# A change to a kernel

A Trainium2 kernel in raw Bass. Each change is traced through the code before it is run; then its result is given, and at the end why.

## The inputs

From the reference program:

~~~python
kernel_name = 'mk_flamingo_gated_d2_seqx_r4_5f97be'
~~~

The reference program's inputs, by name, type and shape:

~~~text
x: float32 [1, 2048, 256]
ctx_2048: float32 [1, 1601, 512]
mask_BxS2_if0: int32 [1, 1601]
g_xattn: float32 [2]
g_ffn: float32 [2]
L0_xattn_W_in: float32 [256, 256]
L0_xattn_b_in: float32 [256]
L0_xattn_g_res: float32 [256]
L0_xattn_g_init: float32 [512]
L0_ffn_base_w: float32 [256, 256]
L0_ffn_base_b: float32 [256]
L0_ffn_lora_A: float32 [256, 8]
L0_ffn_lora_B: float32 [8, 8, 256]
L0_ffn_router_w: float32 [8, 256]
L0_ffn_router_b: float32 [8]
L1_xattn_w_qkv: float32 [768, 256]
L1_xattn_w_proj: float32 [256, 256]
L1_xattn_b_proj: float32 [256]
L1_ffn_expert_weights: float32 [2048, 2]
L1_ffn_expert_indices: int32 [2048, 2]
L1_ffn_w1_A: float32 [512, 256]
L1_ffn_w1_B: float32 [512, 1024]
L1_ffn_w2_A: float32 [512, 1024]
L1_ffn_w2_B: float32 [512, 256]
~~~

## The kernel

This version passes the check below. Parts that the changes do not touch are left out, as marked.

~~~python
import math
from contextlib import ExitStack
import numpy as np
import concourse.bass as bass
from concourse import mybir
F32 = mybir.dt.float32
BF16 = mybir.dt.bfloat16
I32 = mybir.dt.int32
U32 = mybir.dt.uint32
ALU = mybir.AluOpType
ACT = mybir.ActivationFunctionType
AX = mybir.AxisListType.X
P = 128
T, C = 2048, 256
CC = C // P
NT = T // P
U = 4
NC = 1601
CT = -(-NC // P)
TAIL = NC - (CT - 1) * P
HEADS, D = 16, 16
G = 4
NG = HEADS // G
QB = 512
NQ = T // QB
KEYS = T + NC
KT = NT + CT
KPAD = KT * P
CH = 512
# ... lines 30 to 33 left out
SR = SLOTS * D
E, RK, FF = 8, 64, 1024
NF = FF // P
NP = E // 2
R8 = 8
LN_EPS = 1e-5
PR = 3
# ... lines 41 to 47 left out
def build(nc, a, out):
# ... lines 49 to 55 left out
    with ctx:
        def sb(name, shape, dtype=F32, stack=ctx):
            return stack.enter_context(nc.sbuf_tensor(name, shape, dtype))
        def sem(name):
            return ctx.enter_context(nc.semaphore(name))
        sc_ps = [ctx.enter_context(nc.psum_tensor(f"sc_ps{i}", [P, 2, 512], F32)) for i in range(2)]
        pv_ps = ctx.enter_context(nc.psum_tensor("pv_ps", [P, 512], F32))
        mx_ps = [ctx.enter_context(nc.psum_tensor(f"mx_ps{i}", [P, 512], F32)) for i in range(3)]
        tr_ps = mx_ps[2]
        out_bank = [sc_ps[0][:, 0, :], sc_ps[0][:, 1, :], sc_ps[1][:, 0, :], sc_ps[1][:, 1, :]]
        tr_bank = [pv_ps[:, :], mx_ps[0][:, :], mx_ps[1][:, :], tr_ps[:, :]]
        X = sb("X", [P, NT, C])
        cst = sb("cst", [P, C_IOTA])
        ident, tri, ones = cst[:, C_ID:C_ID + P], cst[:, C_TRI:C_TRI + P], cst[:, C_ONE:C_ONE + P]
# ... lines 70 to 77 left out
        rstd = sb("rstd", [P, NT])
        rstd2 = sb("rstd2", [P, NT])
        xs = [sb(f"xs{u}", [P, C]) for u in range(U)]
        hT = [sb(f"hT{u}", [P, CC, P]) for u in range(U)]
# ... lines 82 to 84 left out
        w_pr = sb("w_pr", [P, CC, C])
        b_pr = sb("b_pr", [P, C])
        attn = sb("attn", [P, NT, C])
        values = ExitStack()
        V = sb("V", [P, KT, C], F32, values)
# ... lines 90 to 100 left out
        ph = {}
# ... lines 102 to 104 left out
        lg_ready, ex_ready, m64_ready, m64_tr, m64_ev, lora_mm = (sem(n) for n in (
            "lg_ready", "ex_ready", "m64_ready", "m64_tr", "m64_ev", "lora_mm"))
        c_p0, c_r1, c_p1, c_p2, qk_out = (sem(n) for n in ("c_p0", "c_r1", "c_p1", "c_p2", "qk_out"))
# ... lines 108 to 114 left out
        moe_w_in, tok_in, f_xs, f_tr, f_hT, s1_mm, u_ev, s2_mm, gelu_done, s3_mm, z_ready, y_mm, y_done, y_out = (
            sem(n) for n in ("moe_w_in", "tok_in", "f_xs", "f_tr", "f_hT", "s1_mm", "u_ev", "s2_mm",
                             "gelu_done", "s3_mm", "z_ready", "y_mm", "y_done", "y_out"))
        cb_base = None
        early = ExitStack()
        w_in = sb("w_in", [P, CC, C], F32, early)
        w_b0 = sb("w_b0", [P, CC, C + 2 * R8], F32, early)
        w_qkv = sb("w_qkv", [P, CC, 3 * C], F32, early)
        w_lb = sb("w_lb", [RK, C], F32, early)
        b_in, b_b0 = sb("b_in", [P, C], F32, early), sb("b_b0", [P, C], F32, early)
        b_rt = sb("b_rt", [P, R8], F32, early)
        g_ini = sb("g_ini", [P, C], F32, early)
        g_res = sb("g_res", [P, CC], F32, early)
# ... lines 128 to 141 left out
        lg = [sb(f"lg{u}", [P, R8], F32, early) for u in range(U)]
        lmx = [sb(f"lmx{u}", [P, 1], F32, early) for u in range(U)]
        ex = [sb(f"ex{u}", [P, R8], F32, early) for u in range(U)]
        esum = [sb(f"esum{u}", [P, 1], F32, early) for u in range(U)]
        gate = [sb(f"gate{u}", [P, R8], BF16, early) for u in range(U)]
        m64 = [sb(f"m64{u}", [P, 2 * R8, R8], F32, early) for u in range(U)]
        m64T = [sb(f"m64T{u}", [RK, P], F32, early) for u in range(U)]
        later = ExitStack()
        PB = sb("PB", [P, 3, 4, T], BF16, later)
        CP = sb("CP", [P, 3, CC, CT * P], BF16, later)
        GB = sb("GB", [P, NT, C], F32, later)
        rest = [sb(f"rest{u}", [P, 4 * P], F32, later) for u in range(U)]
# ... lines 154 to 156 left out
        UU = sb("UU", [P, CT, C], F32, early)
        sb("to_PB_end", [P, 3 * 4 * T // 2 - T - 2 * CT * C], F32, early)
        HOT = sb("HOT", [P, CT, T], BF16, early)
# ... lines 160 to 162 left out
        KX = sb("KX", [P, G, KEYS], BF16, att)
        Vg = sb("Vg", [P, KT, G, 2 * D], F32, att)
        QS = [sb(f"QS{i}", [P, G, QB], BF16, att) for i in range(NQ)]
        PX = [sb(f"PX{i}", [P, G, QB], F32, att) for i in range(PR)]
# ... lines 167 to 170 left out
        mrow = sb("mrow", [3 * G, QB], BF16, att)
        oT = sb("oT", [P, QB], F32, att)
        rcp = sb("rcp", [P, 4, G], F32, att)
        att.close()
        values.close()
        moe = ExitStack()
        w1a = sb("w1a", [P, CC, E * RK], F32, moe)
        w1b = sb("w1b", [P, E, FF], F32, moe)
        w2a = sb("w2a", [P, NF, E, RK], F32, moe)
        w2b = sb("w2b", [P, NP, C], F32, moe)
# ... lines 181 to 187 stand in the diff
        CB1 = sb("CB1", [P, QB], F32, moe)
        Z = sb("Z", [P, NP, QB], F32, moe)
        moe.close()
        block = ctx.enter_context(nc.Block())
        EXP0, PV0 = 2, 3
        def step_of(kt, i):
            if kt >= PR:
                return KT * i + kt - PR
            return KT * (i - 1) + max(k for k in range(KT) if k % PR == kt % PR)
        M_OPS = 4 * G * NCH
        LEAD = 4
        def m_ops(kt):
            at = range(M_OPS * (kt + LEAD) // KT, M_OPS * (kt + 1 + LEAD) // KT)
            return [(1 + n // M_OPS, n % M_OPS) for n in at]
        TURN = KT - LEAD
        ring = []
        for qb in range(NQ):
            for kt in range(KT):
                ring += [("m", qb, kt, k) for k in range(len(m_ops(kt)))]
                ring += [("out", qb, 2, 0)] * (kt == 2) + [("turn", qb, TURN, 0)] * (kt == TURN)
# ... lines 208 to 211 left out
        def taken(g, last_use):
# ... lines 213 to 215 left out
            if kind == "m":
                ahead, n = m_ops(kt)[k]
                if known and not 0 <= i + ahead < NG * NQ:
                    return None
                return mx_red, (i + ahead) * M_OPS + n + 1
# ... lines 221 to 223 left out
        def wait_ring(pe, g, use):
            at = ring_at[use] - 3
            while at > -len(ring):
                before = ring[at]
                got = before and taken(g if at >= 0 else g - 1, before)
                if got:
# ... lines 230 to 237 stand in the diff
            sp.dma_start(mask_i[:, :], a["mask"]).then_inc(mask_in, 16)
            sp.dma_start(iota[:, :], a["consts"][:, C_IOTA:C_ALL]).then_inc(consts_in, 16)
            full = (CT - 1) * P
            sp.dma_start(CK[:, 0:CT - 1, :], a["ctx"][0:full, 0:C].rearrange("(j p) c -> p j c", p=P)).then_inc(ck_in, 16)
            sp.dma_start(V[:, NT:KT - 1, :], a["ctx"][0:full, C:2 * C].rearrange("(j p) c -> p j c", p=P)).then_inc(cv_in, 16)
            sp.wait_ge(pads_zero, 1)
            sp.dma_start(CK[0:TAIL, CT - 1, :], a["ctx"][full:NC, 0:C]).then_inc(ck_in, 16)
            sp.dma_start(V[0:TAIL, KT - 1, :], a["ctx"][full:NC, C:2 * C]).then_inc(cv_in, 16)
# ... lines 246 to 249 left out
            for s in range(SLOTS):
                for c in range(CC):
                    sp.dma_start(kd[8 * c:8 * c + 8, D * s:D * s + D, T:KPAD], CP[:, K_PART[s], c, :]).then_inc(ck_out, 16)
            with sp.Fori(0, NT // U) as i:
                sp.wait_ge(c_p2, i * U + U)
                tok = bass.ds(i * QB, QB)
                for s in range(SLOTS):
                    for c in range(CC):
                        sp.dma_start(kd[8 * c:8 * c + 8, D * s:D * s + D, tok], PB[:, K_PART[s], CC + c, tok]).then_inc(qk_out, 16)
                        sp.dma_start(qd[8 * c:8 * c + 8, D * s:D * s + D, tok], PB[:, Q_PART[s], c, tok]).then_inc(qk_out, 16)
            sp.wait_ge(ck_out, 16 * SLOTS * CC)
            sp.wait_ge(qk_out, 16 * SLOTS * CC * 2 * (NT // U))
            sp.wait_ge(c_p2, NT)
# ... lines 263 to 265 left out
            def load_k(dst, done, g, c):
                cols = slice(c * CH, c * CH + width(c))
                sp.dma_start(dst[0:SR, :, cols], kd[bass.ds(g * G, G), :, cols].rearrange("h p k -> p h k")).then_inc(done[c], 16)
# ... lines 269 to 302 left out
            with sp.Fori(1, NG - 1) as g:
# ... lines 304 to 306 left out
            sp.dma_start(w1a[:, :, :], a["w1a"].rearrange("(c p) n -> p c n", p=P)).then_inc(moe_w_in, 16)
            for e in range(E):
                sp.dma_start(w1b[:, e, :], a["w1b"][e]).then_inc(moe_w_in, 16)
            sp.dma_start(w2a[:, :, :, :], a["w2a"].rearrange("(f p) e r -> p f e r", p=P)).then_inc(moe_w_in, 16)
            sp.dma_start(w2b[:, :, :], a["w2b"].rearrange("(a p) c -> p a c", p=P)).then_inc(moe_w_in, 16)
            for k in range(2):
                sp.dma_start(idx[:, k, :], a["idx"][k:k + 1, :].to_broadcast([P, T])).then_inc(tok_in, 16)
                sp.dma_start(wts[:, k, :], a["wts"][k:k + 1, :].to_broadcast([P, T])).then_inc(tok_in, 16)
            with sp.Fori(0, NQ) as b:
                sp.wait_ge(y_done, b * 4 + 4)
                sp.dma_start(out.rearrange("(j p) c -> p j c", p=P)[:, bass.ds(b * 4, 4), :],
                             X[:, bass.ds(b * 4, 4), :]).then_inc(y_out, 16)
            sp.wait_ge(y_out, 16 * NQ)
        @block.gpsimd
        def _(pool):
            pool.memset(CK[:, CT - 1, :], 0.0)
            pool.memset(V[:, KT - 1, :], 0.0)
            for u in range(U):
                pool.memset(m64[u][:, R8:2 * R8, :], 0.0)
# ... lines 326 to 328 left out
            for t in range(NT):
                pool.indirect_dma_start(out=GB[:, t, :], out_offset=None, in_=depool[:, :],
                                        in_offset=bass.IndirectOffsetOnAxis(ap=plug_i[:, t:t + 1], axis=0)).then_inc(gathered, 16)
            pool.wait_ge(gathered, 16 * NT)
            pool.wait_ge(weights_in, 16 * N_W)
            pool.tensor_tensor(out=GB[:, :, :], in0=GB[:, :, :], in1=b_in[:, :].unsqueeze(1).to_broadcast([P, NT, C]),
                               op=ALU.add).then_inc(gb_ready, 1)
            pool.wait_ge(c_p2, NT)
            pool.wait_ge(qk_out, 16 * SLOTS * CC * 2 * (NT // U))
            pool.wait_ge(ck_out, 16 * SLOTS * CC)
# ... lines 339 to 354 left out
        def _(act):
# ... lines 356 to 358 left out
            act.dma_start(w_qkv[:, :, :], a["w_qkv"].rearrange("(c p) n -> p c n", p=P)).then_inc(weights_in, 16)
            act.dma_start(w_pr[:, :, :], a["w_pr"].rearrange("(c p) n -> p c n", p=P)).then_inc(weights_in, 16)
            act.dma_start(w_lb[:, :], a["w_lb"]).then_inc(weights_in, 16)
            act.dma_start(b_in[:, :], a["b_in"].to_broadcast([P, C])).then_inc(weights_in, 16)
            act.dma_start(b_b0[:, :], a["b_b0"].to_broadcast([P, C])).then_inc(weights_in, 16)
            act.dma_start(b_pr[:, :], a["b_pr"].to_broadcast([P, C])).then_inc(weights_in, 16)
            act.dma_start(b_rt[:, :], a["b_rt"].to_broadcast([P, R8])).then_inc(weights_in, 16)
            act.dma_start(g_ini[:, :], a["g_ini"].to_broadcast([P, C])).then_inc(weights_in, 16)
            act.dma_start(g_res[:, :], a["g_res"]).then_inc(weights_in, 16)
# ... lines 368 to 372 left out
            for j in range(CT):
                for h, src in enumerate((CK[:, j, :], V[:, NT + j, :])):
                    act.activation(sq_junk[:, :], src, ACT.Square, accum_out=ss[:, j, h:h + 1]).then_inc(sq_done, 1)
# ... lines 376 to 380 left out
            for j in range(CT):
                act.wait_ge(dep_mm, min(j + 2, CT))
                act.activation(UU[:, j, :], out_bank[j % 4][:, 0:C], ACT.Copy).then_inc(dep_ev, 1)
            for k in range(2 * 4):
                blk, c = divmod(k, CC)
                n = min(4, CT - 4 * blk) * P
                cols = slice(blk * QB, blk * QB + n)
                act.wait_ge(ck_tr, k + 1)
                act.activation(CP[:, 0, c, cols], tr_bank[k % 4][:, 0:n], ACT.Copy).then_inc(ck_p0, 1)
                act.wait_ge(ck_r1, k + 1)
# ... lines 391 to 427 stand in the diff
            act.sem_inc(exp_done, EXP0)
            def block_exps(g, qb):
                i = g * NQ + qb
                for kt in range(KT):
                    r = rows(kt)
                    for p in range(2):
                        if p == 0:
                            act.wait_ge(pv_mm, PV0 + step_of(kt, i) + 1)
                        act.wait_ge(qk_mm, i * 2 * KT + 2 * kt + p + 1)
                        act.activation(PX[kt % PR][0:r, 2 * p:2 * p + 2, :], sc_ps[p][0:r, :, :], ACT.Exp,
                                       scale=D ** -0.5).then_inc(exp_done, 1)
# ... lines 439 to 460 stand in the diff
            base = [0]
            def link(ins):
                cnt[0] += 1
                ins.then_inc(dve, 1)
                v.wait_ge(dve, base[0] + cnt[0])
            def enter(i, per):
                base[0] = fixed[0] + i * per
                cnt[0] = 0
            def leave(n, per):
                assert cnt[0] == per, (cnt[0], per)
                fixed[0] += n * per
                base[0], cnt[0] = fixed[0], 0
            def mark():
                fixed[0] = base[0] + cnt[0]
# ... lines 475 to 489 left out
            v.tensor_scalar(crs[:, :], crs[:, :], 1.0 / (2 * C), 1e-5, ALU.mult, ALU.add).then_inc(sqrt_in, 1)
# ... lines 491 to 494 left out
            for j in range(CT):
                v.scalar_tensor_tensor(out=UU[:, j, :], in0=CK[:, j, :], scalar=crs[:, j:j + 1], in1=g_ini[:, :],
                                       op0=ALU.mult, op1=ALU.mult).then_inc(u_ready, 1)
            v.wait_ge(cnt_mm, 1)
            v.tensor_scalar(bnd[:, :], tr_bank[1][:, 0:NT], 1.0, None, ALU.min).then_inc(cum2_in, 1)
# ... lines 500 to 504 left out
            for k in range(2 * 4):
                blk, c = divmod(k, CC)
                n = min(4, CT - 4 * blk) * P
                cols = slice(blk * QB, blk * QB + n)
                v.wait_ge(ck_p0, k + 1)
                v.tensor_tensor(out=rest[k % 4][:, 0:n], in0=tr_bank[k % 4][:, 0:n], in1=CP[:, 0, c, cols], op=ALU.subtract).then_inc(ck_r1, 1)
                v.wait_ge(ck_p1, k + 1)
                v.tensor_tensor(out=CP[:, 2, c, cols], in0=rest[k % 4][:, 0:n], in1=CP[:, 1, c, cols], op=ALU.subtract).then_inc(ck_p2, 1)
            def update(u, t, o, bias, gate):
                link(v.tensor_tensor(out=tmp[u][:, :], in0=o, in1=bias, op=ALU.add))
                link(v.scalar_tensor_tensor(out=xnew[u][:, :], in0=tmp[u][:, :], scalar=gates[:, gate:gate + 1], in1=X[:, t, :], op0=ALU.mult, op1=ALU.add))
                link(v.bn_stats(bn[:, u, :], xnew[u][:, :]))
                v.tensor_scalar(X[:, t, :], xnew[u][:, :], 1.0, None, ALU.mult).then_inc(dve, 1)
                cnt[0] += 1
                link(v.bn_aggr(mvu[:, u, :], bn[:, u, :]))
                link(v.tensor_scalar(mv[:, t, :], mvu[:, u, :], 1.0, None, ALU.mult))
            def layernorm_scale(n):
# ... lines 522 to 529 stand in the diff
            mark()
            for t in range(NT):
                link(v.bn_stats(bn[:, t % U, :], X[:, t, :]))
                link(v.bn_aggr(mv[:, t, :], bn[:, t % U, :]))
            layernorm_scale(2)
            link(v.tensor_tensor(out=rstd2[:, :], in0=rstd[:, :], in1=rstd[:, :], op=ALU.mult))
            link(v.tensor_tensor(out=rstd2[:, :], in0=rstd2[:, :], in1=mv[:, :, 1], op=ALU.mult))
            v.tensor_scalar(lnv[:, :], rstd2[:, :], 1.0, 1e-5, ALU.mult, ALU.add).then_inc(sqrt_in, 1)
            v.wait_ge(sqrt_out, 3)
            link(v.reciprocal(rstd2[:, :], lns[:, :]))
# ... lines 540 to 597 stand in the diff
                for k, (ahead, n) in list(enumerate(m_ops(kt)))[part]:
                    if isinstance(g, int) and not 0 <= g * NQ + qb + ahead < NG * NQ:
                        continue
                    c, q = divmod(n, 4 * G)
                    v.wait_ge(mx_mm, (g * NQ + qb + ahead) * M_OPS + n + 1)
                    v.reduce_max(mp[:, q, c:c + 1], ring_bank(("m", qb, kt, k))[:, 0:width(c)], AX).then_inc(mx_red, 1)
            def negated_maxima(j):
                v.wait_ge(mx_red, (j + 1) * M_OPS)
                link(v.reduce_max(mm[:, :, :].rearrange("p t h -> p (t h)"), mp[:, :, :], AX))
                link(v.tensor_scalar(mst[:, :, 0, :], mm[:, :, :], -1.0, None, ALU.mult))
                link(v.scalar_tensor_tensor(out=mr[:, :, :], in0=mm[:, :, :], scalar=-1.0, in1=mst[:, :, 0, :], op0=ALU.mult, op1=ALU.subtract))
                link(v.tensor_copy(mst[:, :, 1, :], mr[:, :, :]))
                v.tensor_tensor(out=mst[:, :, 2, :], in0=mr[:, :, :], in1=mst[:, :, 1, :], op=ALU.subtract).then_inc(mst_ready, 1)
            def keep_turned(j, qb):
# ... lines 612 to 614 left out
                v.tensor_copy(mrow[:, :], ring_bank(("turn", qb, TURN, 0))[0:3 * G, :]).then_inc(mrow_ready, 1)
            def evacuate(i):
                v.wait_ge(pv_mm, PV0 + KT * (i + 1))
                v.tensor_copy(oT[:, :], pv_ps[:, :]).then_inc(oT_ready, 1)
            def normalise_out(g, qb, bank):
# ... lines 620 to 623 left out
                v.tensor_tensor(out=attn[:, TOKB[qb], bass.ds(g * G * D, G * D)].rearrange("p t (h d) -> p t h d", h=G),
                                in0=ps[:, :, :, 0:D], in1=rcp[:, :, :].unsqueeze(3).to_broadcast([P, 4, G, D]),
                                op=ALU.mult).then_inc(norm_done, 1)
# ... lines 627 to 647 left out
            mark()
            per = 5 * NQ
            with v.Fori(1, NG - 1) as g:
                enter(g - 1, per)
                group(g)
            leave(NG - 2, per)
            group(NG - 1)
# ... lines 655 to 677 stand in the diff
                                           op0=ALU.is_equal, op1=ALU.mult)
# ... lines 679 to 684 stand in the diff
                for u in range(4):
                    t = b * 4 + u
# ... lines 687 to 693 stand in the diff
                return pe.matmul(o, l, r, start=start, stop=stop)
            pe.wait_ge(consts_in, 32)
            pe.wait_ge(cum_in, 1)
            mm2(tr_bank[0][:, 0:CT], tri, mask_f[:, :])
            mm2(tr_bank[0][:, CT:2 * CT], ones, mask_f[:, :]).then_inc(cum_mm, 1)
            pe.wait_ge(pads_zero, 1)
            pe.wait_ge(hot_ready, CT)
            for t in range(NT):
                for j in range(CT):
                    r = P if j < CT - 1 else TAIL
                    ins = mm2(tr_bank[1][:, t:t + 1], HOT[0:r, j, t * P:(t + 1) * P], onesb[0:r, :], j == 0, j == CT - 1)
            ins.then_inc(cnt_mm, 1)
            pe.wait_ge(cum2_in, 1)
            mm2(tr_bank[2][:, 0:NT], tri, bnd[:, :])
            mm2(tr_bank[2][:, NT:2 * NT], ones, bnd[:, :]).then_inc(cum2_mm, 1)
            for j in range(CT):
# ... lines 710 to 712 left out
                ins = mm2(out_bank[j % 4][:, 0:C], lmat0, UU[:, j, :], True, j == 0)
                if j:
                    ins = mm2(out_bank[j % 4][:, 0:C], lmat1, UU[:, j - 1, :], False, True)
                ins.then_inc(dep_mm, 1)
            for k in range(2 * 4):
                blk, c = divmod(k, CC)
                if k >= 4:
                    pe.wait_ge(ck_p2, k - 3)
                elif k in (0, 1, 2):
                    pe.wait_ge(plug_ready, 1)
                for jj in range(min(4, CT - 4 * blk)):
# ... lines 724 to 771 stand in the diff
                for k, (ahead, n) in list(enumerate(m_ops(kt)))[part]:
                    if isinstance(g, int) and not 0 <= g * NQ + qb + ahead < NG * NQ:
                        continue
                    c, q = divmod(n, 4 * G)
                    t, h = divmod(q, G)
                    gj, qj = g + (qb + ahead) // NQ, (qb + ahead) % NQ
# ... lines 778 to 784 left out
            def turn_maxima(g, qb):
# ... lines 786 to 788 left out
                for t in range(4):
                    ins = pe.matmul(ring_bank(use)[0:3 * G, t * P:(t + 1) * P], mst[:, t, :, :].rearrange("p r h -> p (r h)"), ident_b[:, :],
                                    start=True, stop=True)
                ins.then_inc(mrow_mm, 1)
            def scores(g, qb, kt, p):
# ... lines 794 to 797 left out
                pe.wait_ge(exp_done, i * 2 * KT + 2 * kt + p - 1 + EXP0)
                for h in (2 * p, 2 * p + 1):
                    ins = pe.matmul(sc_ps[p][0:r, h % 2, :], KX[0:SR + 3, h, kt * P:kt * P + r], QS[qb][0:SR + 3, h, :],
                                    start=True, stop=True)
                ins.then_inc(qk_mm, 1)
            def weigh(g, qb, kt):
# ... lines 804 to 808 left out
                for h in range(G):
                    ins = pe.matmul(pv_ps[32 * h:32 * h + 32, :], Vg[0:r, kt, h, :], PX[kt % PR][0:r, h, :],
                                    start=kt == 0, stop=kt == KT - 1)
                ins.then_inc(pv_mm, 1)
            def turn_out(i, bank):
                pe.wait_ge(oT_ready, i + 1)
                for t in range(4):
                    ins = pe.transpose(bank[:, t * P:(t + 1) * P], oT[:, t * P:(t + 1) * P], ident)
# ... lines 817 to 849 left out
            with pe.Fori(1, NG - 1) as g:
                group(g)
            group(NG - 1)
            weigh(NG - 1, NQ - 1, KT - 1)
            pe.wait_ge(mx_red, NG * NQ * M_OPS)
            pe.wait_ge(mrow_ready, NG * NQ)
# ... lines 856 to 879 stand in the diff
                    if f == 0:
                        pe.wait_ge(u_ev, b * NP + p + 1)
                    if n >= 2:
                        pe.wait_ge(gelu_done, b * (NP * NF) + n - 1)
                    for e in range(2):
                        ins = mm2(sc_ps[f % 2][:, e, :], w1b[:, 2 * p + e, f * P:(f + 1) * P], UT[:, p, :])
                    ins.then_inc(s2_mm, 1)
                def down(p, f):
                    n = p * NF + f
                    if f == 0 and p >= 2:
                        pe.wait_ge(z_ready, b * NP + p - 1)
                    pe.wait_ge(gelu_done, b * (NP * NF) + n + 1)
                    for e in range(2):
                        ins = mm2((pv_ps, tr_ps)[p % 2][RK * e:RK * e + RK, :], w2a[:, f, 2 * p + e, :], GE[f % 2][:, e, :], f == 0, f == NF - 1)
                    ins.then_inc(s3_mm, 1)
                for n in range(NP * NF + 1):
                    if n < NP * NF:
# ... lines 897 to 908 stand in the diff
    factor = np.float64(np.exp(-dt))
    c = np.zeros((P, C_ALL), np.float32)
    q, p = np.arange(P)[:, None], np.arange(P)[None, :]
    c[:, C_ID:C_ID + P] = q == p
    c[:, C_TRI:C_TRI + P] = q <= p
    c[:, C_ONE:C_ONE + P] = 1
    c[:, C_L0:C_L0 + P] = np.where(q <= p, factor ** np.maximum(p - q, 0), 0)
    c[:, C_L1:C_L1 + P] = factor ** (p + P - q)
    c[:, C_EC:C_EC + NP] = 2 * np.arange(NP)[None, :] + q // RK
    c[:, C_IOTA:] = np.arange(T)
# ... lines 919 to 952 left out
~~~

## The check

Each version is built for the chip and then run in the instruction-level simulator with its race detector on. The run must end, and the outputs must be finite and agree with the reference within bounds. A version can fail by a data race, a semaphore race, a deadlock, NaN or inf, wrong values, a read of memory that it has not written, or a refusal by the build. The simulator fills memory that was never written with NaN and refuses most reads of bytes that still belong to an earlier tile. The race detector takes semaphore waits and drains, with what follows from them, as order. Queue order serves between TensorE's matmuls and transposes, except in the row-tile case below; on another engine it does not order a compute instruction's write after an earlier compute instruction's read, whatever the distance. It also counts as data races, when nothing orders them, two engines on one PSUM bank and 32-partition quadrant, reads included; two matmuls from different row tiles of one tiling mode into one bank and quadrant; and two Pool instructions in which different Q7 cores both read or both write the same 16 partitions, the cores being counted from each operand's start partition. A wait on an engine's compute instruction covers its earlier compute instructions. Most reads of SBUF or PSUM bytes last written under another tensor's name are refused, padding included.

## Change 1, to the kernel above

~~~diff
--- before.py
+++ after.py
@@ -181,7 +181,7 @@
         idx = sb("idx", [P, 2, T], I32, moe)
         wts = sb("wts", [P, 2, T], F32, moe)
         ecol = cst[:, C_EC:C_EC + NP]
-        XT = sb("XT", [P, CC, QB], F32, moe)
+        XT = sb("XT", [P, CC, T], F32, moe)
         UT = sb("UT", [P, NP, QB], F32, moe)
         GE = [sb(f"GE{i}", [P, 2, QB], F32, moe) for i in range(2)]
         CB = sb("CB", [P, NP, QB], F32, moe)
@@ -230,8 +230,30 @@
                     pe.wait_ge(*got)
                     return
                 at -= 3
+        XT_AT = [6, 12, 18, 24]
         N_W = 13
         TOKB = [slice(4 * i, 4 * i + 4) for i in range(NQ)]
+        BODIES = NT // U
+        def tile(i, u, ahead):
+            t = i * U + u + ahead
+            if isinstance(i, int) and not 0 <= t < NT:
+                return None
+            return t, (u + ahead) % U
+        def run_slots(eng, slot, enter=None, leave=None, mark=None):
+            for i in (-1,):
+                for u in range(U):
+                    slot(i, u)
+            if mark:
+                mark()
+            with eng.Fori(0, BODIES - 1) as i:
+                if enter:
+                    enter(i)
+                for u in range(U):
+                    slot(i, u)
+            if leave:
+                leave()
+            for u in range(U):
+                slot(BODIES - 1, u)
         @block.sync
         def _(sp):
             sp.dma_start(cst[:, :], a["consts"][:, 0:C_IOTA]).then_inc(consts_in, 16)
@@ -391,37 +413,42 @@
                 act.activation(CP[:, 1, c, cols], rest[k % 4][:, 0:n], ACT.Copy).then_inc(ck_p1, 1)
             sqrt(lns[:, :], lnv[:, :], 2)
             sqrt(lns[:, :], lnv[:, :], 3)
-            with act.Fori(0, NT // U) as i:
-                for u in range(U):
-                    act.wait_ge(ph["a", "xT_mm"], i * U + u + 1)
+            def slot_a(i, u):
+                if at := tile(i, u, 3):
+                    act.wait_ge(ph["a", "xT_mm"], at[0] + 1)
                     for c in range(CC):
-                        ins = act.activation(hT[u][:, c, :], tr_bank[u][:, c * P:(c + 1) * P], ACT.Copy, scale=g_res[:, c:c + 1])
+                        ins = act.activation(hT[at[1]][:, c, :], tr_bank[at[1]][:, c * P:(c + 1) * P], ACT.Copy, scale=g_res[:, c:c + 1])
                     ins.then_inc(ph["a", "hT_ready"], 1)
-            def copy_hT(n, u, i):
-                act.wait_ge(ph[n, "xT_mm"], i * U + u + 1)
-                act.activation(hT[u][:, :, :].rearrange("p c t -> p (c t)"), tr_bank[u][:, 0:C], ACT.Copy).then_inc(ph[n, "hT_ready"], 1)
+            run_slots(act, slot_a)
+            def copy_hT(n, at):
+                if at:
+                    t, u = at
+                    act.wait_ge(ph[n, "xT_mm"], t + 1)
+                    act.activation(hT[u][:, :, :].rearrange("p c t -> p (c t)"), tr_bank[u][:, 0:C], ACT.Copy).then_inc(ph[n, "hT_ready"], 1)
             sqrt(lns[:, :], lnv[:, :], 4)
-            with act.Fori(0, NT // U) as i:
-                for u in range(U):
-                    copy_hT("b", u, i)
-                for u in range(U):
-                    act.wait_ge(lg_ready, i * U + u + 1)
-                    act.activation(ex[u][:, :], lg[u][:, :], ACT.Exp, accum_out=esum[u][:, :]).then_inc(ex_ready, 1)
-                for u in range(U):
-                    act.wait_ge(m64_tr, i * U + u + 1)
-                    act.activation(m64T[u][:, :], tr_bank[u][0:RK, C:C + P], ACT.Copy, scale=2.0).then_inc(m64_ev, 1)
+            def slot_b(i, u):
+                if at := tile(i, u, 2):
+                    t, w = at
+                    act.wait_ge(lg_ready, t + 1)
+                    act.activation(ex[w][:, :], lg[w][:, :], ACT.Exp, accum_out=esum[w][:, :]).then_inc(ex_ready, 1)
+                if at := tile(i, u, 1):
+                    t, w = at
+                    act.wait_ge(m64_tr, t + 1)
+                    act.activation(m64T[w][:, :], tr_bank[w][0:RK, C:C + P], ACT.Copy, scale=2.0).then_inc(m64_ev, 1)
+                copy_hT("b", tile(i, u, 4))
+            run_slots(act, slot_b)
             sqrt(lns[:, :], lnv[:, :], 5)
-            with act.Fori(0, NT // U) as i:
-                for u in range(U):
-                    copy_hT("c", u, i)
-                for u in range(U):
-                    cols = bass.ds(i * QB + u * P, P)
-                    act.wait_ge(ph["c", "out_mm"], i * U + u + 1)
-                    act.activation(PB[:, 0, :, cols], out_bank[u].rearrange("p (k t) -> p k t", k=4), ACT.Copy).then_inc(c_p0, 1)
-                for u in range(U):
-                    cols = bass.ds(i * QB + u * P, P)
-                    act.wait_ge(c_r1, i * U + u + 1)
-                    act.activation(PB[:, 1, :, cols], rest[u][:, :].rearrange("p (k t) -> p k t", k=4), ACT.Copy).then_inc(c_p1, 1)
+            def slot_c(i, u):
+                if at := tile(i, u, 1):
+                    t, w = at
+                    act.wait_ge(ph["c", "out_mm"], t + 1)
+                    act.activation(PB[:, 0, :, bass.ds(t * P, P)], out_bank[w].rearrange("p (k t) -> p k t", k=4), ACT.Copy).then_inc(c_p0, 1)
+                if at := tile(i, u, 0):
+                    t, w = at
+                    act.wait_ge(c_r1, t + 1)
+                    act.activation(PB[:, 1, :, bass.ds(t * P, P)], rest[w][:, :].rearrange("p (k t) -> p k t", k=4), ACT.Copy).then_inc(c_p1, 1)
+                copy_hT("c", tile(i, u, 3))
+            run_slots(act, slot_c)
             act.wait_ge(qk_out, 16 * SLOTS * CC * 2 * (NT // U))
             act.wait_ge(ck_out, 16 * SLOTS * CC)
             act.wait_ge(c_p2, NT)
@@ -439,22 +466,26 @@
             with act.Fori(0, NG) as g:
                 for qb in range(NQ):
                     block_exps(g, qb)
-            with act.Fori(0, NT // U) as i:
-                for u in range(U):
-                    copy_hT("e", u, i)
+            run_slots(act, lambda i, u: copy_hT("e", tile(i, u, 3)))
             sqrt(lns[:, :], lnv[:, :], 6)
-            with act.Fori(0, NQ) as b:
-                for u in range(4):
-                    act.wait_ge(f_tr, b * 4 + u + 1)
-                    act.activation(XT[:, :, u * P:(u + 1) * P], tr_bank[u][:, 0:C].rearrange("p (c t) -> p c t", c=CC),
-                                   ACT.Copy).then_inc(f_hT, 1)
+            def keep_xT(b, u):
+                act.wait_ge(f_tr, b * 4 + u + 1)
+                act.activation(XT[:, :, bass.ds(b * QB + u * P, P)], mx_ps[u % 2][:, 0:C].rearrange("p (c t) -> p c t", c=CC),
+                               ACT.Copy).then_inc(f_hT, 1)
+            def token_block(b, last):
                 for p in range(NP):
                     act.wait_ge(s1_mm, b * NP + p + 1)
                     act.activation(UT[:, p, :], mx_ps[p % 2][:, :], ACT.Copy).then_inc(u_ev, 1)
-                for p in range(NP):
-                    for f in range(NF):
-                        act.wait_ge(s2_mm, b * (NP * NF) + p * NF + f + 1)
-                        act.activation(GE[f % 2][:, :, :], sc_ps[f % 2][:, :, :], ACT.Gelu).then_inc(gelu_done, 1)
+                for n in range(NP * NF):
+                    act.wait_ge(s2_mm, b * (NP * NF) + n + 1)
+                    act.activation(GE[n % 2][:, :, :], sc_ps[n % 2][:, :, :], ACT.Gelu).then_inc(gelu_done, 1)
+                    if n in XT_AT and not last:
+                        keep_xT(b + 1, XT_AT.index(n))
+            for u in range(4):
+                keep_xT(0, u)
+            with act.Fori(0, NQ - 1) as b:
+                token_block(b, False)
+            token_block(NQ - 1, True)
         @block.vector
         def _(v):
             cnt = [0]
@@ -522,8 +553,10 @@
                 v.tensor_scalar(lnv[:, :], mv[:, :, 1], 1.0, LN_EPS, ALU.mult, ALU.add).then_inc(sqrt_in, 1)
                 v.wait_ge(sqrt_out, n)
                 link(v.reciprocal(rstd[:, :], lns[:, :]))
-            def normalise(u, i, scale, done):
-                t = i * U + u
+            def normalise(at, scale, done):
+                if not at:
+                    return
+                t, u = at
                 v.tensor_scalar(xs[u][:, :], X[:, t, :], mv[:, t, 0:1], scale[:, bass.ds(t, 1)],
                                 ALU.subtract, ALU.mult).then_inc(done, 1)
             v.wait_ge(x_in, 16)
@@ -540,58 +573,54 @@
             link(v.tensor_tensor(out=rstd[:, :], in0=rstd[:, :], in1=rstd2[:, :], op=ALU.mult))
             v.wait_ge(tanh_done, 1)
             v.wait_ge(gb_ready, 1)
-            mark()
-            with v.Fori(0, NT // U) as i:
-                enter(i, 6 * U)
-                for u in range(U):
-                    normalise(u, i, rstd, ph["a", "xs_ready"])
-                for u in range(U):
-                    t = i * U + u
-                    v.wait_ge(ph["a", "out_mm"], t + 1)
-                    update(u, t, out_bank[u][:, 0:C], GB[:, t, :], 0)
-            leave(NT // U, 6 * U)
+            def slots(slot, per):
+                run_slots(v, slot, lambda i: enter(i, per * U), lambda: leave(BODIES - 1, per * U), mark)
+                mark()
+            def linear_slots(n, source, bias, gate):
+                def slot(i, u):
+                    if at := tile(i, u, 0):
+                        t, w = at
+                        v.wait_ge(ph[n, "out_mm"], t + 1)
+                        update(w, t, out_bank[w][:, 0:C], bias(t), gate)
+                    source(tile(i, u, 4))
+                slots(slot, 6)
+            linear_slots("a", lambda at: normalise(at, rstd, ph["a", "xs_ready"]), lambda t: GB[:, t, :], 0)
             layernorm_scale(4)
-            mark()
-            with v.Fori(0, NT // U) as i:
-                enter(i, 10 * U)
-                for u in range(U):
-                    normalise(u, i, rstd, ph["b", "xs_ready"])
-                for u in range(U):
-                    v.wait_ge(ph["b", "out_mm"], i * U + u + 1)
-                    link(v.tensor_tensor(out=lg[u][:, :], in0=out_bank[u][:, C:C + R8], in1=b_rt[:, :], op=ALU.add))
-                    link(v.reduce_max(lmx[u][:, :], lg[u][:, :], AX))
-                    v.tensor_scalar(lg[u][:, :], lg[u][:, :], lmx[u][:, :], None, ALU.subtract).then_inc(lg_ready, 1)
-                for u in range(U):
-                    v.wait_ge(ex_ready, i * U + u + 1)
-                    link(v.reciprocal(esum[u][:, :], esum[u][:, :]))
-                    link(v.tensor_scalar(gate[u][:, :], ex[u][:, :], esum[u][:, :], None, ALU.mult))
-                    v.tensor_tensor(out=m64[u][:, 0:R8, :],
-                                    in0=out_bank[u][:, C + R8:C + 2 * R8].unsqueeze(1).to_broadcast([P, R8, R8]),
-                                    in1=gate[u][:, :].unsqueeze(2).to_broadcast([P, R8, R8]), op=ALU.mult).then_inc(m64_ready, 1)
-                for u in range(U):
-                    t = i * U + u
+            def slot_b(i, u):
+                if at := tile(i, u, 2):
+                    t, w = at
+                    v.wait_ge(ph["b", "out_mm"], t + 1)
+                    link(v.tensor_tensor(out=lg[w][:, :], in0=out_bank[w][:, C:C + R8], in1=b_rt[:, :], op=ALU.add))
+                    link(v.reduce_max(lmx[w][:, :], lg[w][:, :], AX))
+                    v.tensor_scalar(lg[w][:, :], lg[w][:, :], lmx[w][:, :], None, ALU.subtract).then_inc(lg_ready, 1)
+                if at := tile(i, u, 1):
+                    t, w = at
+                    v.wait_ge(ex_ready, t + 1)
+                    link(v.reciprocal(esum[w][:, :], esum[w][:, :]))
+                    link(v.tensor_scalar(gate[w][:, :], ex[w][:, :], esum[w][:, :], None, ALU.mult))
+                    v.tensor_tensor(out=m64[w][:, 0:R8, :],
+                                    in0=out_bank[w][:, C + R8:C + 2 * R8].unsqueeze(1).to_broadcast([P, R8, R8]),
+                                    in1=gate[w][:, :].unsqueeze(2).to_broadcast([P, R8, R8]), op=ALU.mult).then_inc(m64_ready, 1)
+                if at := tile(i, u, 0):
+                    t, w = at
                     v.wait_ge(lora_mm, t + 1)
-                    update(u, t, out_bank[u][:, 0:C], b_b0[:, :], 1)
-            leave(NT // U, 10 * U)
+                    update(w, t, out_bank[w][:, 0:C], b_b0[:, :], 1)
+                normalise(tile(i, u, 4), rstd, ph["b", "xs_ready"])
+            slots(slot_b, 10)
             layernorm_scale(5)
-            mark()
-            with v.Fori(0, NT // U) as i:
-                enter(i, U)
-                for u in range(U):
-                    normalise(u, i, rstd, ph["c", "xs_ready"])
-                for u in range(U):
-                    cols = bass.ds(i * QB + u * P, P)
-                    v.wait_ge(c_p0, i * U + u + 1)
-                    v.tensor_tensor(out=rest[u][:, :].rearrange("p (k t) -> p k t", k=4),
-                                    in0=out_bank[u].rearrange("p (k t) -> p k t", k=4), in1=PB[:, 0, :, cols],
+            def slot_c(i, u):
+                if at := tile(i, u, 0):
+                    t, w = at
+                    v.wait_ge(c_p0, t + 1)
+                    v.tensor_tensor(out=rest[w][:, :].rearrange("p (k t) -> p k t", k=4),
+                                    in0=out_bank[w].rearrange("p (k t) -> p k t", k=4), in1=PB[:, 0, :, bass.ds(t * P, P)],
                                     op=ALU.subtract).then_inc(c_r1, 1)
-                    link(v.tensor_copy(V[:, i * U + u, :], tr_bank[u][:, C:2 * C]))
-                for u in range(U):
-                    cols = bass.ds(i * QB + u * P, P)
-                    v.wait_ge(c_p1, i * U + u + 1)
-                    v.tensor_tensor(out=PB[:, 2, :, cols], in0=rest[u][:, :].rearrange("p (k t) -> p k t", k=4),
-                                    in1=PB[:, 1, :, cols], op=ALU.subtract).then_inc(c_p2, 1)
-            leave(NT // U, U)
+                    link(v.tensor_copy(V[:, t, :], tr_bank[w][:, C:2 * C]))
+                    v.wait_ge(c_p1, t + 1)
+                    v.tensor_tensor(out=PB[:, 2, :, bass.ds(t * P, P)], in0=rest[w][:, :].rearrange("p (k t) -> p k t", k=4),
+                                    in1=PB[:, 1, :, bass.ds(t * P, P)], op=ALU.subtract).then_inc(c_p2, 1)
+                normalise(tile(i, u, 4), rstd, ph["c", "xs_ready"])
+            slots(slot_c, 1)
             v.wait_ge(qk_out, 16 * SLOTS * CC * 2 * (NT // U))
             v.wait_ge(ck_out, 16 * SLOTS * CC)
             def maxima(g, qb, kt, part=slice(0, None)):
@@ -655,23 +684,16 @@
             evacuate(NG * NQ - 1)
             normalise_out(NG - 1, NQ - 1, mx_ps[0])
             v.wait_ge(norm_done, NG * NQ)
-            mark()
-            with v.Fori(0, NT // U) as i:
-                enter(i, 6 * U)
-                for u in range(U):
-                    v.tensor_copy(xs[u][:, :], attn[:, i * U + u, :]).then_inc(ph["e", "xs_ready"], 1)
-                for u in range(U):
-                    t = i * U + u
-                    v.wait_ge(ph["e", "out_mm"], t + 1)
-                    update(u, t, out_bank[u][:, 0:C], b_pr[:, :], 2)
-            leave(NT // U, 6 * U)
+            def take_attn(at):
+                if at:
+                    v.tensor_copy(xs[at[1]][:, :], attn[:, at[0], :]).then_inc(ph["e", "xs_ready"], 1)
+            linear_slots("e", take_attn, lambda t: b_pr[:, :], 2)
             layernorm_scale(6)
+            for u in range(4):
+                normalise((u, u), rstd, f_xs)
             v.wait_ge(tok_in, 64)
             mark()
-            with v.Fori(0, NQ) as b:
-                enter(b, 2 * NP)
-                for u in range(4):
-                    normalise(u, b, rstd, f_xs)
+            def token_block(b, last):
                 tok = bass.ds(b * QB, QB)
                 for p in range(NP):
                     v.scalar_tensor_tensor(out=CB[:, p, :], in0=idx[:, 0, tok], scalar=ecol[:, p:p + 1], in1=wts[:, 0, tok],
@@ -679,6 +701,10 @@
                     link(v.scalar_tensor_tensor(out=CB1[:, :], in0=idx[:, 1, tok], scalar=ecol[:, p:p + 1], in1=wts[:, 1, tok],
                                                 op0=ALU.is_equal, op1=ALU.mult))
                     link(v.tensor_tensor(out=CB[:, p, :], in0=CB[:, p, :], in1=CB1[:, :], op=ALU.add))
+                if not last:
+                    v.wait_ge(f_tr, b * 4 + 4)
+                    for u in range(4):
+                        normalise((b * 4 + 4 + u, u), rstd, f_xs)
                 for p in range(NP):
                     v.wait_ge(s3_mm, b * (NP * NF) + (p + 1) * NF)
                     v.tensor_tensor(out=Z[:, p, :], in0=(pv_ps, tr_ps)[p % 2][:, :], in1=CB[:, p, :], op=ALU.mult).then_inc(z_ready, 1)
@@ -687,7 +713,11 @@
                     v.wait_ge(y_mm, t + 1)
                     v.scalar_tensor_tensor(out=X[:, t, :], in0=out_bank[u][:, 0:C], scalar=gates[:, 3:4],
                                            in1=X[:, t, :], op0=ALU.mult, op1=ALU.add).then_inc(y_done, 1)
-            leave(NQ, 2 * NP)
+            with v.Fori(0, NQ - 1) as b:
+                enter(b, 2 * NP)
+                token_block(b, False)
+            leave(NQ - 1, 2 * NP)
+            token_block(NQ - 1, True)
         @block.tensor
         def _(pe):
             def mm2(o, l, r, start=True, stop=True):
@@ -724,48 +754,57 @@
                     ins = pe.transpose(tr_bank[k % 4][:, jj * P:(jj + 1) * P], CK[:, 4 * blk + jj, c * P:(c + 1) * P], ident)
                 ins.then_inc(ck_tr, 1)
             pe.wait_ge(ck_p2, 8)
-            def transposes(n, u, i):
-                pe.wait_ge(ph[n, "xs_ready"], i * U + u + 1)
-                for c in range(CC):
-                    ins = pe.transpose(tr_bank[u][:, c * P:(c + 1) * P], xs[u][:, c * P:(c + 1) * P], ident)
-                ins.then_inc(ph[n, "xT_mm"], 1)
-            def project(n, u, i, w, stop=True):
-                pe.wait_ge(ph[n, "hT_ready"], i * U + u + 1)
+            def turn(n, at):
+                if at:
+                    t, u = at
+                    pe.wait_ge(ph[n, "xs_ready"], t + 1)
+                    for c in range(CC):
+                        ins = pe.transpose(tr_bank[u][:, c * P:(c + 1) * P], xs[u][:, c * P:(c + 1) * P], ident)
+                    ins.then_inc(ph[n, "xT_mm"], 1)
+            def project(n, at, w, stop=True):
+                t, u = at
+                pe.wait_ge(ph[n, "hT_ready"], t + 1)
                 for c in range(CC):
                     ins = mm2(out_bank[u][:, 0:C], hT[u][:, c, :], w[:, c, 0:C], c == 0, stop and c == CC - 1)
                 return ins
+            def linear_slot(n, w):
+                def slot(i, u):
+                    turn(n, tile(i, u, 3))
+                    if at := tile(i, u, 2):
+                        project(n, at, w).then_inc(ph[n, "out_mm"], 1)
+                return slot
             pe.wait_ge(weights_in, 16 * N_W)
-            with pe.Fori(0, NT // U) as i:
-                for u in range(U):
-                    transposes("a", u, i)
-                for u in range(U):
-                    project("a", u, i, w_in).then_inc(ph["a", "out_mm"], 1)
-            with pe.Fori(0, NT // U) as i:
-                for u in range(U):
-                    transposes("b", u, i)
-                for u in range(U):
-                    pe.wait_ge(ph["b", "hT_ready"], i * U + u + 1)
+            run_slots(pe, linear_slot("a", w_in))
+            def base_and_router(at):
+                if at:
+                    t, u = at
+                    pe.wait_ge(ph["b", "hT_ready"], t + 1)
                     for c in range(CC):
                         mm2(out_bank[u][:, C:C + 2 * R8], hT[u][:, c, :], w_b0[:, c, C:C + 2 * R8], c == 0, c == CC - 1)
-                    project("b", u, i, w_b0, stop=False).then_inc(ph["b", "out_mm"], 1)
-                for u in range(U):
-                    pe.wait_ge(m64_ready, i * U + u + 1)
-                    pe.transpose(tr_bank[u][:, C:C + P], m64[u][:, :, :].rearrange("p e r -> p (e r)"), ident).then_inc(m64_tr, 1)
-                for u in range(U):
-                    pe.wait_ge(m64_ev, i * U + u + 1)
-                    mm2(out_bank[u][:, 0:C], m64T[u][:, :], w_lb[:, :], False, True).then_inc(lora_mm, 1)
-            with pe.Fori(0, NT // U) as i:
-                for u in range(U):
-                    transposes("c", u, i)
-                for u in range(U):
-                    pe.wait_ge(ph["c", "hT_ready"], i * U + u + 1)
+                    project("b", at, w_b0, stop=False).then_inc(ph["b", "out_mm"], 1)
+            def slot_b(i, u):
+                base_and_router(tile(i, u, 3))
+                if at := tile(i, u, 1):
+                    t, w = at
+                    pe.wait_ge(m64_ready, t + 1)
+                    pe.transpose(tr_bank[w][:, C:C + P], m64[w][:, :, :].rearrange("p e r -> p (e r)"), ident).then_inc(m64_tr, 1)
+                    pe.wait_ge(m64_ev, t + 1)
+                    mm2(out_bank[w][:, 0:C], m64T[w][:, :], w_lb[:, :], False, True).then_inc(lora_mm, 1)
+                turn("b", tile(i, u, 4))
+            run_slots(pe, slot_b)
+            def slot_c(i, u):
+                turn("c", tile(i, u, 3))
+                if at := tile(i, u, 2):
+                    t, w = at
+                    pe.wait_ge(ph["c", "hT_ready"], t + 1)
                     for c in range(CC):
-                        mm2(tr_bank[u][:, C:2 * C], hT[u][:, c, :], w_qkv[:, c, 2 * C:3 * C], c == 0, c == CC - 1)
+                        mm2(tr_bank[w][:, C:2 * C], hT[w][:, c, :], w_qkv[:, c, 2 * C:3 * C], c == 0, c == CC - 1)
                     for k in range(4):
                         for c in range(CC):
-                            ins = mm2(out_bank[u][:, k * P:(k + 1) * P], w_qkv[:, c, k * P:(k + 1) * P], hT[u][:, c, :],
+                            ins = mm2(out_bank[w][:, k * P:(k + 1) * P], w_qkv[:, c, k * P:(k + 1) * P], hT[w][:, c, :],
                                       c == 0, c == CC - 1)
                     ins.then_inc(ph["c", "out_mm"], 1)
+            run_slots(pe, slot_c)
             pe.wait_ge(c_p2, NT)
             pe.sem_inc(pv_mm, PV0)
             def maxima(g, qb, kt, part):
@@ -856,24 +895,22 @@
             pe.wait_ge(norm_done, NG * NQ - 1)
             turn_out(NG * NQ - 1, mx_ps[0])
             pe.wait_ge(norm_done, NG * NQ)
-            with pe.Fori(0, NT // U) as i:
-                for u in range(U):
-                    transposes("e", u, i)
-                for u in range(U):
-                    project("e", u, i, w_pr).then_inc(ph["e", "out_mm"], 1)
-            pe.wait_ge(moe_w_in, 16 * (E + 3))
-            with pe.Fori(0, NQ) as b:
-                for u in range(4):
-                    pe.wait_ge(f_xs, b * 4 + u + 1)
-                    for c in range(CC):
-                        ins = pe.transpose(tr_bank[u][:, c * P:(c + 1) * P], xs[u][:, c * P:(c + 1) * P], ident)
-                    ins.then_inc(f_tr, 1)
+            run_slots(pe, linear_slot("e", w_pr))
+            def turn_tokens(b, u):
+                t = b * 4 + u
+                pe.wait_ge(f_xs, t + 1)
+                if u >= 2:
+                    pe.wait_ge(f_hT, t - 1)
+                for c in range(CC):
+                    ins = pe.transpose(mx_ps[u % 2][:, c * P:(c + 1) * P], xs[u][:, c * P:(c + 1) * P], ident)
+                ins.then_inc(f_tr, 1)
+            def token_block(b, last):
                 pe.wait_ge(f_hT, b * 4 + 4)
                 for p in range(NP):
                     if p >= 2:
                         pe.wait_ge(u_ev, b * NP + p - 1)
                     for c in range(CC):
-                        ins = mm2(mx_ps[p % 2][:, :], w1a[:, c, p * P:(p + 1) * P], XT[:, c, :], c == 0, c == CC - 1)
+                        ins = mm2(mx_ps[p % 2][:, :], w1a[:, c, p * P:(p + 1) * P], XT[:, c, bass.ds(b * QB, QB)], c == 0, c == CC - 1)
                     ins.then_inc(s1_mm, 1)
                 def up(p, f):
                     n = p * NF + f
@@ -897,12 +934,19 @@
                         up(*divmod(n, NF))
                     if n:
                         down(*divmod(n - 1, NF))
+                    if n in XT_AT and not last:
+                        turn_tokens(b + 1, XT_AT.index(n))
                 pe.wait_ge(z_ready, b * NP + NP)
                 for u in range(4):
                     for p in range(NP):
-                        ins = mm2(out_bank[u][:, 0:C], Z[:, p, u * P:(u + 1) * P], w2b[:, p, :],
-                                  p == 0, p == NP - 1)
+                        ins = mm2(out_bank[u][:, 0:C], Z[:, p, u * P:(u + 1) * P], w2b[:, p, :], p == 0, p == NP - 1)
                     ins.then_inc(y_mm, 1)
+            for u in range(4):
+                turn_tokens(0, u)
+            pe.wait_ge(moe_w_in, 16 * (E + 3))
+            with pe.Fori(0, NQ - 1) as b:
+                token_block(b, False)
+            token_block(NQ - 1, True)
 def constants():
     logp = np.float32(-1e-3)
     dt = np.float32(-np.log(-np.expm1(logp)))
~~~

### Trace

1. The hunks, in order.
   - `XT` goes from `[P, CC, QB]` to `[P, CC, T]`.
   - New helpers `XT_AT`, `BODIES`, `tile`, `run_slots`.
   - ACT: phases a, b, c, e become software-pipelined slots. The token blocks (`f_tr`, `s1_mm`, `s2_mm`, `mx_ps`, `XT`) copy the next block's XT in the middle of a block.
   - Vector: `normalise` takes a tile tuple; phases a, b, c, e become slots; the next block's `normalise` moves to before the Z stage.
   - PE: slots for phases a, b, c, e; `turn_tokens` into `mx_ps[u % 2]`; the token blocks lose their leading `f_xs` waits and transposes.

2. Space: does +12 KiB fit? The moe stack is w1a 4, w1b 32, w2a 16, w2b 4, idx 16, wts 16, XT 16, UT 8, GE 8, CB 8, CB1 2, Z 8 = 138 KiB. The visible persistent tensors (X 16, attn 16, xs 4, hT 4, w_pr 2, b_pr 1, cst about 3) add about 46 KiB. Against about 208 KiB usable, the visible part leaves more than 20 KiB. The DMA-loaded tensors stand before XT, so their addresses do not move. The tensors after XT are first written after attention has finished.

3. Tile coverage. The prologue has i=-1, the loop i=0..2, the tail i=3. For `ahead=3`: prologue u=1..3 gives 0,1,2; loop 3..14; tail 15. For `ahead=4`: 0..3, then 4..15, then nothing. For `ahead=0`: nothing, 0..11, 12..15. The buffer index `(u+ahead)%4` equals t%4. Each tile is met once.

4. Vector counts. `update` raises dve 6 times; 4 tiles make 24 = `per * U`. Phase b has 2+2+6 = 10 per tile; phase c has 1. The b prologue adds links outside the loop (tiles 0 and 1 for lg, tile 0 for gate), and `mark()` after it takes them into `fixed`. The token block has 2 links for each of 4 p, which equals `2 * NP`. The asserts hold.

5. Phases a and e: is `out_bank[t%4]` rewritten too soon? PE project(t) waits hT_ready t+1, from ACT after xT_mm t+1, from PE after xs_ready t+1, which Vector raises after update(t-4) in the same slot. For `tr_bank`, turn(t) comes after project(t-2), which waited hT_ready. `xs` is rewritten after out_mm of the tile four earlier. Closed by these chains.

6. Phase b: does it deadlock? With slot s, PE does base(s+3), m64 and lora(s+1), turn(s+4). At s=-1, base(2) needs hT(2) from ACT s=-2; m64(0) needs Vector gate(0) at s=-1, after lg(1), whose out_mm came from PE s=-2. ACT then does ex(1), m64T(0), and PE goes on to lora(0). A middle trip, s=5: base(8) uses hT(8) from ACT s=4; update(5) uses lora(5) from PE s=4. The last update, 15, uses lora at s=14. No cycle. `ex` is rewritten after lg_ready of t+4, which Vector raises after gate(t); `lg` after ex_ready; `m64` after lora_mm; `m64T` after a later m64_tr. All ordered.

7. Phase c: PE turn(t) writes a bank whose columns C:2C Vector read for t-4. xs_ready(t) follows that linked `tensor_copy`. `rest[w]` is read by the PB2 subtraction, then rewritten four tiles on: the linked copy of the next tile covers the earlier subtraction. At s=0, ACT p0(1) needs qkv(1) from PE s=-1, and p1(0) needs c_r1(1), available after c_p0(1). No cycle.

8. Token transposes. At n=6, `turn_tokens(b+1, 0)` writes mx_ps[0], last read by ACT's UT copy for p=2. PE has waited on gelu_done, and ACT's Gelu follows all four UT copies, so that read is covered. At n=18, u=2 waits f_hT t-1, so copy 0 of that block is done. `xs` is rewritten after `v.wait_ge(f_tr, b * 4 + 4)`. XT columns of different blocks do not overlap. V reaches the next block's `normalise` without needing PE's current block, so there is no deadlock.

9. `sc_ps` across token blocks: what keeps `up(0, 0)` of block 1 from overwriting the y results of block 0? `out_bank[0]` and `out_bank[1]` are `sc_ps[0][:, 0, :]` and `sc_ps[0][:, 1, :]`. At the end of block 0, PE writes y there and raises y_mm to 1..4. Vector then runs `v.wait_ge(y_mm, t + 1)` and reads `in0=out_bank[u][:, 0:C]`, raising y_done.

   In the old code PE began block 1 with `pe.wait_ge(f_xs, b * 4 + u + 1)`, and Vector raised those f_xs in block 1, after block 0's y reads. That wait was the link.

10. The new waits of PE in block 1, up to its first `sc_ps` write:
   - `f_hT >= 8`: raised by ACT during block 0, at n=6,12,18,24; it rests on f_xs 5..8, which Vector raises before Z of block 0, hence before the y reads.
   - `u_ev >= 5` and 6 for p=2, 3 of the s1 stage, then `u_ev >= 5` for f==0: from ACT, which waited only on `s1_mm` from PE itself.
   - `n >= 2` gates gelu_done; n=0 and n=1 have no such wait.

   ACT does not wait on y_done or on anything Vector raises after z_ready. PE's last wait on Vector, `z_ready >= 4`, precedes the y matmuls. Only SP waits y_done, for the output DMA. So PE's `mm2(sc_ps[f % 2][:, e, :], ...)` for n=0 and n=1 is unordered with Vector's reads of out_bank[0..3]. The first later wait that covers those reads is f_xs 9 at n=6 of block 1, six steps too late.

   The Trainium skill's PSUM page says that a TensorE write and a VectorE read on one bank and quadrant at once are a collision that the hardware does not arbitrate. Here the bytes are even the same, columns 0:C.

11. Other end-of-block reuse. `pv_ps` and `tr_ps` are covered by z_ready before y. CB is rewritten after y_mm, which follows z_ready. Z is rewritten after y_mm as well. GE[n%2] is rewritten by ACT after s2_mm(n), and PE issues up(n) after down(n-2). These close.

12. Forecast: the slot pipelines hold; the token blocks lose the one link between Vector's y reads and the next block's `up` matmuls. The missing order exists on every schedule, for block 0 to 1 and onward, and no earlier fault stands before it. A data race on the `sc_ps` banks is expected.

Verdict before the run: it fails with a data race (chance of passing: 4 in 100).

### Result

The version failed with a data race.

~~~text
PsumBankConflict: PSUM bank conflict (core 0): PE WRITE(sc_ps0) and the earlier DVE READ(sc_ps0) both use PSUM bank 0, partitions 0-31, and nothing orders them: the earlier instruction is DVE instruction #2816 and engine PE is only synchronized with DVE instructions through #2815.
Prior Instruction I-8752 : DVE TensorScalarPtr out=[dt.float32@X_set:R[DVE_tmp_8750][[4096, 128], [1, 256]]] in=[dt.float32@sc_ps0_set:[[1024, 128], [1, 256]], dt.float32@gates_set+3:[[4, 128], [1, 1]], dt.float32@X_set:R[DVE_tmp_8750][[4096, 128], [1, 256]]] op0=AluOpType.mult reverse0=False op1=AluOpType.add reverse1=False apply_transpose=False is_tensor_scalar_addr=False is_scalar_tensor_tensor=True is_tensor_tensor_scan=False negate_second_output=False  update:S[y_done]++1
Current Instruction I-18307 :  PE Matmult wait:S[u_ev]>=R[PE_tmp_18296] out=[dt.float32@sc_ps0_set:[[1024, 128], [1, 512]]] in=[dt.float32@UT_set:[[2048, 128], [1, 512]], dt.float32@w1b_set:[[8192, 128], [1, 128]]] start_tensor_calc=True stop_tensor_calc=True tile_size=(128, 128) tile_position=(0, 0) 
~~~

## Trying a fix

Step 10 found this. Current I-18307 is `up(0, 0)`, waiting on `u_ev` and writing `sc_ps0`; prior I-8752, DVE #2816, reads `out_bank[0]` and raises `y_done`. PE is synchronized through #2815, consistent with block 0's last `z_ready`. One `y_done` wait before the `n` loop covers both `sc_ps` tensors.

~~~diff
--- before.py
+++ after.py
@@ -930,4 +930,5 @@
                         ins = mm2((pv_ps, tr_ps)[p % 2][RK * e:RK * e + RK, :], w2a[:, f, 2 * p + e, :], GE[f % 2][:, e, :], f == 0, f == NF - 1)
                     ins.then_inc(s3_mm, 1)
+                pe.wait_ge(y_done, b * 4)
                 for n in range(NP * NF + 1):
                     if n < NP * NF:
~~~

At block b, `y_done` of at least `b * 4` covers every earlier read of `out_bank[0]` to `out_bank[3]`, before `up` at n=0 and n=1. PE has already issued the y matmuls that Vector needs, so no cycle forms. Block 0 waits for 0, which holds at once. Only Vector raises `y_done`, in order, and SP's count stays. The remaining risk is a later race in the token blocks that this one hid; the chains for `XT`, `xs`, `GE`, `CB` and `Z` close. Chance of passing: 92 in 100.

The patched version passed the check.

The run confirms that `pe.wait_ge(y_done, b * 4)` supplies the missing order and that no later fault was hidden behind it; the patched version was not run on a chip. The patch cures the fault and keeps the slots and early `normalise`. It gives up overlap of `up(0, 0)` with the last y reads, two of which touch only `sc_ps[1]`; the s1 matmuls stay ahead of the wait. The `if f == 0:` place in `up`, limited to `p == 0`, would also serve.

## Why change 1 failed

The deciding rule is the check's: two engines on one PSUM bank and quadrant need order between them, reads included. Before the change, the `f_xs` waits that opened each block supplied it, because Vector raised them after the previous block's y reads. The Trainium skill's PSUM page makes it a hardware collision that is not arbitrated. A chip could be harmed by wrong data or `PSUM_COLLISION` whenever the two overlap, and Vector would read wrong values if the `up` write came first; timing was not run.

The trace in hindsight. The forecast was right. Steps 9 and 10 decided it, and they hold: step 9 found the `f_xs` link that the change removes, and step 10 showed that block 1's waits before its first `up` rest on nothing that Vector does after z_ready 4. The passing run settles, for the simulator, that the tensors of step 2 fit, the slot pipelines of steps 3 to 7 and the token transposes of step 8, since the patched version leaves them unaltered. Step 2 counted only the printed tensors, so its margin left the left-out ones open.

To carry over. When a software pipeline moves a producer's signal earlier in a loop, list what the old wait on it also ordered, here the previous block's reads of PSUM banks under another alias, and find a wait that still covers each.
